# A change to a kernel

A Trainium2 kernel in Tile for eight cores. Each change is traced through the code before it is run; then its result is given, and at the end why.

## The inputs

From the reference program:

~~~python
kernel_name = 'mk_conv_preact_d1_conv_nchw256_r4_735293'
_drawn_inputs = setup_float32
def setup_float32(seed: int=0):
    np.random.seed(seed)
    _w = jnp.asarray
    def _rec_inputs():
        import jax
        import jax.numpy as jnp
        _gk = jax.random.key(0)
        x = -0.0002091 + 1 * jax.random.normal(jax.random.fold_in(_gk, 1), (32, 64, 56, 56), jnp.float32)
        return x
    x = _rec_inputs()
    def _L0_conv_setup():
        import jax, jax.numpy as jnp
        import numpy as np
        B, CIN, COUT, H, W, K, KH, KW = (32, 64, 64, 56, 56, 4, 3, 3)
        STRIDE, PAD = ((1, 1), [(1, 1), (1, 1)])
        key = jax.random.key(0)
        ks = jax.random.split(key, 8)
        s_w = 1.0 / np.sqrt(CIN * KH * KW)
        return {'x': jax.random.normal(ks[0], (B, CIN, H, W), jnp.float32), 'weight': jax.random.normal(ks[1], (K, COUT, CIN, KH, KW), jnp.float32) * s_w, 'bias': jax.random.normal(ks[2], (K, COUT), jnp.float32) * s_w, 'fc1_w': jax.random.normal(ks[3], (K, CIN), jnp.float32) / np.sqrt(CIN), 'fc1_b': jax.random.normal(ks[4], (K,), jnp.float32) * 0.01, 'fc2_w': jax.random.normal(ks[5], (K, K), jnp.float32) / np.sqrt(K), 'fc2_b': jax.random.normal(ks[6], (K,), jnp.float32) * 0.01}
    _L0_conv_all = _L0_conv_setup()
    _L0_conv_in = {k: v for k, v in _L0_conv_all.items() if k in ('weight', 'bias', 'fc1_w', 'fc1_b', 'fc2_w', 'fc2_b')}
    del _L0_conv_all
    return {'x': x, 'L0_conv_weight': _L0_conv_in['weight'], 'L0_conv_bias': _L0_conv_in['bias'], 'L0_conv_fc1_w': _L0_conv_in['fc1_w'], 'L0_conv_fc1_b': _L0_conv_in['fc1_b'], 'L0_conv_fc2_w': _L0_conv_in['fc2_w'], 'L0_conv_fc2_b': _L0_conv_in['fc2_b']}
def setup_float32(seed=0):
    import zlib
    import numpy as np
    out = dict(_drawn_inputs(seed))
    spreads = {}
    factors = {'L0_conv_bias': 3.014,
     'L0_conv_fc1_w': 8.0,
     'L0_conv_fc1_b': 8.0,
     'L0_conv_fc2_w': 8.0,
     'L0_conv_fc2_b': 8.0}
    for name, (base, spread) in spreads.items():
        noise = np.random.default_rng([zlib.crc32(name.encode()), seed]).standard_normal(out[name].shape)
        drawn = base * np.exp(spread * noise) if base else spread * noise
        out[name] = jnp.asarray(drawn.astype(out[name].dtype))
    for name, factor in factors.items():
        out[name] = (out[name] * factor).astype(out[name].dtype)
    return out
def setup_inputs():
    return {k: jnp.asarray(v).astype(jnp.bfloat16) for k, v in setup_float32(0).items()}
~~~

## The kernel

This version passes the check below.

~~~python
import numpy as np
from concourse import bass, mybir
from concourse.libnrt import ArmIdentity
from concourse.kernels.custom_comms.operand import get_peer_info
F32 = mybir.dt.float32
BF16 = mybir.dt.bfloat16
ALU = mybir.AluOpType
ACTF = mybir.ActivationFunctionType
AX = mybir.AxisListType
ET = mybir.EngineType
EPS = 1e-5
UNITS = 4
W = 56
ROWS = [[5, 7, 8, 8], [7, 7, 7, 7], [7, 7, 7, 7], [7, 7, 7, 7]]
CHUNKS = [(u, sum(rs[:i]), r) for u, rs in enumerate(ROWS) for i, r in enumerate(rs)]
TAPS = [(dy, dx) for dx in (0, -1, 1) for dy in (0, -1, 1)]
def input_shard_spec():
    return {"x": (("core_a", "core_b", "hbm"), None, None, None)}
def _consts():
    c = np.arange(128) % 64
    n = 28 * W
    g = (c[:, None] // 2 == c[None, :] // 2).astype(np.float32) / (4 * n)
    same = (c[:, None] == c[None, :]).astype(np.float32) / (2 * n)
    eye = np.eye(128, 4, dtype=np.float32)
    return np.ascontiguousarray(np.concatenate([g, same - g, eye], axis=1))
def _eye():
    c = np.arange(128) % 64
    return (c[:, None] == np.arange(64)[None, :]).astype(np.float32)
def flat(a):
    return a.rearrange("p a b -> p (a b)")
def kernel(tc, ins, outs):
    nc = tc.nc
    x, out = ins["x"], outs[0]
    w, cb = ins["L0_conv_weight"], ins["L0_conv_bias"]
    f1w, f1b = ins["L0_conv_fc1_w"], ins["L0_conv_fc1_b"]
    f2w, f2b = ins["L0_conv_fc2_w"], ins["L0_conv_fc2_b"]
    o = out.rearrange("(r u) c (h y) w -> u r h c (y w)", r=8, h=2)
    xv = x.rearrange("u c y w -> u c (y w)")
    gtab = nc.inline_tensor(_consts())
    etab = nc.inline_tensor(_eye())
    cores = {a.logical: a.pa for a in (ArmIdentity(k, n=128) for k in range(128))}
    with (
        tc.sbuf_pool(name="sb", bufs=1) as sb,
        tc.psum_pool(name="pc", bufs=3) as pc,
        tc.psum_pool(name="pa", bufs=3) as pa,
        tc.psum_pool(name="ps", bufs=1) as ps,
    ):
        xr = [sb.tile([128, 30, W], BF16, name=f"xr{u}") for u in range(UNITS)]
        xn = [sb.tile([128, 30, W], BF16, name=f"xn{u}") for u in range(UNITS)]
        kt = sb.tile([128, 260], F32, name="kt")
        eye = sb.tile([128, 64], F32, name="eye")
        wt = sb.tile([128, 2, 576], BF16, name="wt")
        row = sb.tile([1, 4, 4], BF16, name="row")
        row2 = sb.tile([1, 4], BF16, name="row2")
        rowb = sb.tile([1, 4], BF16, name="rowb")
        f1 = sb.tile([4, 64], BF16, name="f1")
        bt = sb.tile([4, 64], BF16, name="bt")
        land = [sb.tile([128, 8, r * W], BF16, name=f"land{k}") for k, (u, q, r) in enumerate(CHUNKS)]
        warm = sb.tile([128, 256], BF16, name="warm")
        gm, dm = kt[:, 0:128], kt[:, 128:256]
        class Batch:
            def __init__(s, us):
                s.us, s.n = us, len(us)
                t = lambda name, shape, dt=F32: sb.tile(shape, dt, name=f"{name}_{us[0]}")
                n = s.n
                s.P = 2
                s.st = t("st", [128, 2, n, 2] if n > 1 else [128, 2, 2])
                s.me = t("me", [128, 2, n])
                s.nv = t("nv", [128, n])
                s.d = t("d", [128, n])
                s.lnv = t("lnv", [128, n])
                s.rstd = t("rstd", [128, n])
                s.pooled = t("pooled", [64, n])
                s.lt = t("lt", [128, n, 4, 5])
                s.lg = t("lg", [128, n, 4])
                s.nmx = t("nmx", [128, n])
                s.e = t("e", [128, n, 4])
                s.s = t("s", [128, n])
                s.r = t("r", [128, n])
                s.at = t("at", [128, n, 4])
                s.ab = t("ab", [128, n, 4])
                s.am = t("am", [128, 2, n, 64], BF16)
                s.aggb = t("aggb", [128, n])
                s.wd = t("wd", [128, 9, n, 128], BF16)
                s.junk = t("junk", [128, 28, W], BF16)
                s.junk2 = t("junk2", [128, 28, W], BF16)
            def slot(s, q, i, part):
                return s.st[:, part, q : q + 1] if s.n == 1 else s.st[:, q, i, part : part + 1]
        b0, b1 = Batch([0]), Batch([1, 2, 3])
        units = {u: (b, i) for b in (b0, b1) for i, u in enumerate(b.us)}
        with tc.manual_schedule(engines={ET.PE, ET.DVE, ET.Activation, ET.SP, ET.Pool}):
            def half(u, r0, r1, engs):
                for h, eng in enumerate(engs):
                    lo, hi = (r0, r1 + (r1 == 28)) if h == 0 else (r0 - (r0 == 0), r1)
                    eng.dma_start(
                        out=flat(xr[u][64 * h : 64 * h + 64, 1 + lo : 1 + hi, :]),
                        in_=xv[u, :, (28 * h + lo) * W : (28 * h + hi) * W],
                    )
            nc.vector.memset(warm[:], 0.0)
            half(0, 0, 28, (nc.sync, nc.sync))
            nc.scalar.preload_act_table_set("natural_log_exp_and_others")
            nc.sync.dma_start(out=kt[:], in_=gtab[:])
            nc.sync.dma_start(out=row[0:1, :, :], in_=f2w.rearrange("(a j) k -> a j k", a=1))
            nc.sync.dma_start(out=f1[:], in_=f1w[:, :])
            nc.sync.dma_start(out=rowb[0:1, :], in_=f1b.rearrange("(a j) -> a j", a=1))
            nc.sync.dma_start(out=row2[0:1, :], in_=f2b.rearrange("(a j) -> a j", a=1))
            nc.sync.dma_start(out=wt[:], in_=w.rearrange("(j k) o i a b -> (k o) j (i a b)", j=2))
            nc.sync.dma_start(out=eye[:], in_=etab[:])
            nc.sync.dma_start(out=bt[:], in_=cb[:, :])
            for u in range(1, UNITS):
                half(u, 0, 28, (nc.sync, nc.sync))
            pid = nc.sync.partition_id()
            ones = sb.tile([1, 128], BF16, name="ones")
            nc.gpsimd.memset(b0.st[:], 0.0)
            for u in range(UNITS):
                nc.gpsimd.memset(xr[u][0:64, 0:1, :], 0.0)
                nc.gpsimd.memset(xr[u][64:128, 29:30, :], 0.0)
            nc.gpsimd.memset(ones[:], 1.0)
            e4 = sb.tile([4, 6], BF16, name="e4")
            for c in range(3):
                nc.gpsimd.tensor_copy(
                    e4[:, 2 * c : 2 * c + 2], kt[0:4, 256:260].rearrange("p (b a) -> p a b", b=2)[:, c % 2, :]
                )
            nc.gpsimd.memset(b1.st[:], 0.0)
            for b in (b0, b1):
                nc.gpsimd.memset(b.wd[0:64, :, :, 64:128], 0.0)
                nc.gpsimd.memset(b.wd[64:128, :, :, 0:64], 0.0)
            dummy = pa.tile([128, 512], F32, name="ag")
            def heat(count, cols):
                for _ in range(count):
                    nc.tensor.matmul(
                        dummy[:, 0:cols], warm[:, 0:128], warm[:, 0:cols], start=True, stop=True, skip_group_check=True
                    )
            def vsum(b, u, part, r0, r1):
                i = b.us.index(u)
                nc.vector.tensor_scalar(
                    flat(b.junk[:, r0:r1, :]), flat(xr[u][:, 1 + r0 : 1 + r1, :]), 1.0, 0.0, ALU.mult, ALU.add,
                    accum_out=b.slot(0, i, part),
                )
            def vsq(b, u, part, r0, r1):
                i = b.us.index(u)
                a = flat(xr[u][:, 1 + r0 : 1 + r1, :])
                nc.vector.scalar_tensor_tensor(
                    flat(b.junk[:, r0:r1, :]), a, 1.0, a, ALU.mult, ALU.mult, accum_out=b.slot(1, i, part)
                )
            def asq(b, u, part, r0, r1):
                i = b.us.index(u)
                nc.scalar.activation(
                    flat(b.junk2[:, r0:r1, :]), flat(xr[u][:, 1 + r0 : 1 + r1, :]), ACTF.Square,
                    accum_out=b.slot(1, i, part),
                )
            def moments_first(b):
                mm = lambda d, l, r, first, last: nc.tensor.matmul(d, l, r, start=first, stop=last, skip_group_check=True)
                pst = ps.tile([128, 64], F32, name="pst")
                pd = pa.tile([128, 512], F32, name="ag")
                b.pd = pd[:, 0:1]
                mm(pst[:, 0:2], gm, b.st[:, 0], True, False)
                heat(1, 128)
                mm(pst[:, 0:2], gm, b.st[:, 1], False, True)
                mm(pd[:, 0:1], dm, b.st[:, 1, 0:1], True, True)
                nc.vector.tensor_scalar(b.nv[:], pst[:, 0:1], pst[:, 0:1], pst[:, 1:2], ALU.mult, ALU.subtract)
                nc.vector.tensor_scalar(b.nv[:], b.nv[:], 0.0, EPS, ALU.min, ALU.subtract)
                nc.scalar.activation(b.lnv[:], b.nv[:], ACTF.Ln, scale=-1.0)
                nc.scalar.activation(b.rstd[:], b.lnv[:], ACTF.Exp, scale=-0.5)
                nc.vector.tensor_copy(b.me[:, 0], pst[:, 0:1])
            def moments(b):
                n, P = b.n, b.P
                pst = ps.tile([128, 64], F32, name="pst")
                pd = pa.tile([128, 512], F32, name="ag")
                nc.tensor.matmul(
                    pst[:, 0 : 2 * n * P], gm, b.st[:].rearrange("p a b c -> p (a b c)"), start=True, stop=True, skip_group_check=True
                )
                nc.tensor.matmul(
                    pd[:, 0 : n * P], dm, b.st[:, 0].rearrange("p b c -> p (b c)"), start=True, stop=True, skip_group_check=True
                )
                nc.vector.tensor_reduce(
                    b.me[:].rearrange("p a b -> p (a b)"),
                    pst[:, 0 : 2 * n * P].rearrange("p (a c) -> p a c", c=P), AX.X, ALU.add,
                )
                nc.vector.tensor_tensor(b.nv[:], b.me[:, 0], b.me[:, 0], ALU.mult)
                nc.vector.tensor_tensor(b.nv[:], b.nv[:], b.me[:, 1], ALU.subtract)
                nc.vector.tensor_scalar(b.nv[:], b.nv[:], 0.0, EPS, ALU.min, ALU.subtract)
                nc.scalar.activation(b.lnv[:], b.nv[:], ACTF.Ln, scale=-1.0)
                nc.scalar.activation(b.rstd[:], b.lnv[:], ACTF.Exp, scale=-0.5)
                nc.vector.tensor_reduce(
                    b.d[:], pd[:, 0 : n * P].rearrange("p (a c) -> p a c", c=P), AX.X, ALU.add
                )
                b.pd = b.d
            def norm(u, r0, r1):
                b, i = units[u]
                nc.vector.tensor_scalar(
                    flat(xn[u][:, r0:r1, :]), flat(xr[u][:, r0:r1, :]),
                    b.me[:, 0, i : i + 1], b.rstd[:, i : i + 1], ALU.subtract, ALU.mult,
                )
                if r0 == 0:
                    nc.vector.memset(xn[u][0:64, 0:1, :], 0.0)
                if r1 == 30:
                    nc.vector.memset(xn[u][64:128, 29:30, :], 0.0)
            def hidden(b):
                nc.vector.tensor_tensor(b.pooled[:], b.pd[0:64], b.rstd[0:64], ALU.mult)
                b.z = ps.tile([128, 64], F32, name="sp")
                for i in range(b.n):
                    zz = b.z[:, 4 * i : 4 * i + 4]
                    nc.tensor.matmul(zz, ones[:], rowb[:], start=True, stop=False, skip_group_check=True)
                    nc.tensor.matmul(
                        zz, b.pooled[:, i : i + 1].broadcast_to([64, 128]), f1T[:], start=False, stop=True, skip_group_check=True
                    )
            def logits(b):
                for i in range(b.n):
                    nc.vector.scalar_tensor_tensor(
                        b.lt[:, i, :, 0:4], b.z[:, 4 * i : 4 * i + 4].unsqueeze(1).broadcast_to([128, 4, 4]), 0.0,
                        rep[:, 0:16].rearrange("p (a b) -> p a b", b=4), ALU.max, ALU.mult,
                    )
                nc.vector.tensor_reduce(b.lg[:], b.lt[:], AX.X, ALU.add)
                nc.vector.tensor_reduce(b.nmx[:], b.lg[:], AX.X, ALU.max, negate=True)
                for i in range(b.n):
                    nc.scalar.activation(b.e[:, i], b.lg[:, i], ACTF.Exp, bias=b.nmx[:, i : i + 1])
            def fold(b):
                n = b.n
                if n == 1:
                    nc.vector.tensor_tensor(
                        b.am[:, :, 0], eye[:].unsqueeze(1).broadcast_to([128, 2, 64]),
                        b.e[:, 0, 0:2].unsqueeze(2).broadcast_to([128, 2, 64]), ALU.mult,
                    )
                nc.vector.tensor_reduce(b.s[:], b.e[:], AX.X, ALU.add)
                nc.vector.reciprocal(b.r[:], b.s[:])
                if n > 1:
                    nc.vector.tensor_tensor(b.at[:], b.e[:], b.r[:].unsqueeze(2).broadcast_to([128, n, 4]), ALU.mult)
                    for j in range(2):
                        nc.vector.tensor_tensor(
                            b.am[:, j], eye[:].unsqueeze(1).broadcast_to([128, n, 64]),
                            b.at[:, :, j : j + 1].broadcast_to([128, n, 64]), ALU.mult,
                        )
            def bias(b):
                n = b.n
                if n == 1:
                    nc.vector.scalar_tensor_tensor(b.ab[:, 0], b.e[:, 0], b.r[:], rep[:, 20:24], ALU.mult, ALU.mult, accum_out=b.aggb[:])
                else:
                    nc.vector.tensor_tensor(b.ab[:], b.at[:], rep[:, 20:24].unsqueeze(1).broadcast_to([128, n, 4]), ALU.mult)
                    nc.vector.tensor_reduce(b.aggb[:], b.ab[:], AX.X, ALU.add)
            def aggregate(b):
                n = b.n
                step = 3 if n == 1 else 2
                for t0 in range(0, 9, step):
                    m = min(step, 9 - t0)
                    ag = pa.tile([128, 512], F32, name="ag")
                    for i in range(m):
                        dy, dx = TAPS[t0 + i]
                        tap = (dy + 1) * 3 + dx + 1
                        for j in range(2):
                            lw = wt[:, j, :].rearrange("p (i t) -> p t i", t=9)[:, tap, :]
                            for h in range(2):
                                nc.tensor.matmul(
                                    ag[64 * h : 64 * h + 64, 64 * n * i : 64 * n * (i + 1)], lw,
                                    b.am[:, j].rearrange("p a b -> p (a b)"), start=(j == 0), stop=(j == 1), skip_group_check=True,
                                )
                    v = lambda h: ag[64 * h : 64 * h + 64, 0 : 64 * n * m].rearrange("p (t f) -> p t f", f=64)
                    d = lambda h: b.wd[64 * h : 64 * h + 64, t0 : t0 + m, :, 64 * h : 64 * h + 64].rearrange("p t n f -> p (t n) f")
                    for h in range(2):
                        if t0 // step % 2 == 0:
                            if n == 1:
                                nc.vector.tensor_scalar(d(h), v(h), b.r[64 * h : 64 * h + 64], None, ALU.mult)
                            else:
                                nc.vector.tensor_copy(d(h), v(h))
                        else:
                            nc.scalar.activation(d(h), v(h), ACTF.Copy, scale=b.r[64 * h : 64 * h + 64] if n == 1 else 1.0)
            accs = {}
            def conv(k):
                u, q, rows = CHUNKS[k]
                b, i = units[u]
                acc = pc.tile([128, 8, W], F32, name="acc")
                accs[k] = acc
                for n, (dy, dx) in enumerate(TAPS):
                    r0 = q + 1 + dy
                    ow = slice(max(0, -dx), W - max(0, dx))
                    iw = slice(max(0, dx), W + min(0, dx))
                    nc.tensor.matmul(
                        acc[:, 0:rows, ow], b.wd[:, n, i, :], xn[u][:, r0 : r0 + rows, iw],
                        start=(n == 0), stop=(n == 8), skip_group_check=True,
                    )
            def evac(k):
                u, q, rows = CHUNKS[k]
                b, i = units[u]
                nc.vector.scalar_tensor_tensor(
                    land[k][:, 0, :], flat(accs.pop(k)[:, 0:rows, :]), b.aggb[:, i : i + 1],
                    flat(xr[u][:, 1 + q : 1 + q + rows, :]), ALU.add, ALU.add,
                )
            heat(18, 256)
            asq(b0, 0, 1, 0, 25)
            vsq(b0, 0, 0, 25, 28)
            vsum(b0, 0, 1, 0, 28)
            moments_first(b0)
            sp = ps.tile([128, 64], F32, name="sp")
            mm = lambda d, l, r: nc.tensor.matmul(d, l, r, start=True, stop=True, skip_group_check=True)
            for h in range(2):
                for c in range(2):
                    p, a = slice(64 * h, 64 * h + 64), (c + h) % 2
                    mm(sp[p, 8 * c : 8 * c + 8], ones[:, 0:64], row[:].rearrange("p (b a) k -> p a b k", b=2)[:, a])
                    mm(sp[p, 16 + 2 * c : 18 + 2 * c], ones[:, 0:64], row2[:].rearrange("p (b a) -> p a b", b=2)[:, a])
            mm(sp[0:64, 24:28], f1[:], e4[:, 0:4].rearrange("p (a b) -> p b a", b=2))
            rep = sb.tile([128, 24], F32, name="rep")
            nc.vector.tensor_copy(rep[:, 0:20], sp[:, 0:20])
            f1T = sb.tile([64, 4], F32, name="f1T")
            nc.vector.tensor_copy(f1T[:], sp[0:64, 24:28])
            for b in (b0, b1):
                for i in range(b.n):
                    nc.gpsimd.tensor_copy(b.lt[:, i, :, 4:5], rep[:, 16:20].unsqueeze(2))
            heat(2, 128)
            hidden(b0)
            norm(0, 0, 9)
            heat(10, 128)
            logits(b0)
            norm(0, 9, 17)
            fold(b0)
            aggregate(b0)
            norm(0, 17, 30)
            sp2 = ps.tile([128, 64], F32, name="sp")
            mm(sp2[0:64, 0:4], bt[:], e4[:, 0:4])
            mm(sp2[64:128, 0:4], bt[:], e4[:, 2:6])
            conv(0)
            conv(1)
            nc.vector.tensor_copy(rep[:, 20:24], sp2[:, 0:4])
            bias(b0)
            asq(b1, 1, 0, 0, 28)
            vsum(b1, 1, 0, 0, 28)
            asq(b1, 2, 0, 0, 28)
            asq(b1, 3, 0, 0, 14)
            evac(0)
            vsum(b1, 2, 0, 0, 28)
            vsum(b1, 3, 0, 0, 28)
            evac(1)
            vsq(b1, 3, 1, 14, 28)
            conv(2)
            moments(b1)
            conv(3)
            hidden(b1)
            norm(1, 0, 30)
            logits(b1)
            evac(2)
            fold(b1)
            evac(3)
            aggregate(b1)
            bias(b1)
            for k in range(4, 16):
                conv(k)
                if k in (5, 8):
                    norm(2 if k == 5 else 3, 0, 30)
                evac(k)
        K = len(CHUNKS)
        with tc.collective(replica_groups=[list(range(8))], shared_outs=[t[:, 1:8, :] for t in land], sems=K) as cc:
            for arm in tc.SwitchCoreId([ET.Pool], n=128):
                rank = arm.logical % 8
                base = arm.logical - rank
                if rank == 0:
                    cc.wait_entry_barrier(synchronizes=[t[:, 1:8, :] for t in land])
                    arrivals = sum(
                        get_peer_info(cores[base + s], arm.pa).peer_dma_mask.bit_count() for s in range(1, 8)
                    )
                    for k in range(K):
                        cc.wait_inc(cc.sems[k], arrivals, acquire=[land[k][:, 1:8, :]])
                else:
                    to = get_peer_info(arm.pa, cores[base])
                    for k in range(K):
                        cc.remote_dma(
                            land[k][:, rank, :],
                            land[k][:, 0, :],
                            remote_sem=cc.sems[k],
                            pid=to.peer_pid,
                            routing_id=to.peer_routing_id,
                            dma_engine_mask=to.peer_dma_mask,
                        )
        with tc.If(pid == 0):
            for k, (u, q, rows) in enumerate(CHUNKS):
                f = slice(q * W, (q + rows) * W)
                for lo in (0, 1) if k == 0 else (0,):
                    for h in range(2):
                        hi = 1 if k == 0 and lo == 0 else 8
                        nc.sync.dma_start(
                            out=o[u, lo:hi, h, :, f].rearrange("r c f -> c r f"), in_=land[k][64 * h : 64 * h + 64, lo:hi, :]
                        )
~~~

## The check

Each version is built for the chip and then run in the instruction-level simulator with its race detector on. The run must end, and the outputs must be finite and agree with the reference within bounds. A version can fail by a data race, a semaphore race, a deadlock, NaN or inf, wrong values, a read of memory that it has not written, or a refusal by the build. The simulator fills memory that was never written with NaN and refuses most reads of bytes that still belong to an earlier tile. Tile gives a tile its slot at its first write; tiles of one tag take their slots in the order in which the code first writes them, while other ready work may be reordered; a deadlock over slots is found when the kernel is built.

## Change 1, to the kernel above

~~~diff
--- before.py
+++ after.py
@@ -11,7 +11,7 @@
 EPS = 1e-5
 UNITS = 4
 W = 56
-ROWS = [[5, 7, 8, 8], [7, 7, 7, 7], [7, 7, 7, 7], [7, 7, 7, 7]]
+ROWS = [[5, 9], [7, 7], [7, 7], [7, 7]]
 CHUNKS = [(u, sum(rs[:i]), r) for u, rs in enumerate(ROWS) for i, r in enumerate(rs)]
 TAPS = [(dy, dx) for dx in (0, -1, 1) for dy in (0, -1, 1)]
 def input_shard_spec():
@@ -25,7 +25,7 @@
     return np.ascontiguousarray(np.concatenate([g, same - g, eye], axis=1))
 def _eye():
     c = np.arange(128) % 64
-    return (c[:, None] == np.arange(64)[None, :]).astype(np.float32)
+    return (c[:, None] == np.arange(64)[None, :]).astype(mybir.dt.np(BF16))
 def flat(a):
     return a.rearrange("p a b -> p (a b)")
 def kernel(tc, ins, outs):
@@ -34,28 +34,29 @@
     w, cb = ins["L0_conv_weight"], ins["L0_conv_bias"]
     f1w, f1b = ins["L0_conv_fc1_w"], ins["L0_conv_fc1_b"]
     f2w, f2b = ins["L0_conv_fc2_w"], ins["L0_conv_fc2_b"]
-    o = out.rearrange("(r u) c (h y) w -> u r h c (y w)", r=8, h=2)
+    o = out.rearrange("(r u) c (h b y) w -> u r h b c (y w)", r=8, h=2, b=2)
     xv = x.rearrange("u c y w -> u c (y w)")
     gtab = nc.inline_tensor(_consts())
     etab = nc.inline_tensor(_eye())
     cores = {a.logical: a.pa for a in (ArmIdentity(k, n=128) for k in range(128))}
     with (
         tc.sbuf_pool(name="sb", bufs=1) as sb,
-        tc.psum_pool(name="pc", bufs=3) as pc,
+        tc.psum_pool(name="pc", bufs=4) as pc,
         tc.psum_pool(name="pa", bufs=3) as pa,
         tc.psum_pool(name="ps", bufs=1) as ps,
     ):
         xr = [sb.tile([128, 30, W], BF16, name=f"xr{u}") for u in range(UNITS)]
         xn = [sb.tile([128, 30, W], BF16, name=f"xn{u}") for u in range(UNITS)]
         kt = sb.tile([128, 260], F32, name="kt")
-        eye = sb.tile([128, 64], F32, name="eye")
+        eye = sb.tile([128, 64], BF16, name="eye")
         wt = sb.tile([128, 2, 576], BF16, name="wt")
+        wo = sb.tile([128, 2, 9, 64], BF16, name="wo")
         row = sb.tile([1, 4, 4], BF16, name="row")
         row2 = sb.tile([1, 4], BF16, name="row2")
         rowb = sb.tile([1, 4], BF16, name="rowb")
         f1 = sb.tile([4, 64], BF16, name="f1")
         bt = sb.tile([4, 64], BF16, name="bt")
-        land = [sb.tile([128, 8, r * W], BF16, name=f"land{k}") for k, (u, q, r) in enumerate(CHUNKS)]
+        land = [sb.tile([128, 8, 2, r * W], BF16, name=f"land{k}") for k, (u, q, r) in enumerate(CHUNKS)]
         warm = sb.tile([128, 256], BF16, name="warm")
         gm, dm = kt[:, 0:128], kt[:, 128:256]
         class Batch:
@@ -81,13 +82,13 @@
                 s.ab = t("ab", [128, n, 4])
                 s.am = t("am", [128, 2, n, 64], BF16)
                 s.aggb = t("aggb", [128, n])
-                s.wd = t("wd", [128, 9, n, 128], BF16)
+                s.wd = t("wd", [128, 9, n, 64], BF16)
                 s.junk = t("junk", [128, 28, W], BF16)
                 s.junk2 = t("junk2", [128, 28, W], BF16)
             def slot(s, q, i, part):
                 return s.st[:, part, q : q + 1] if s.n == 1 else s.st[:, q, i, part : part + 1]
-        b0, b1 = Batch([0]), Batch([1, 2, 3])
-        units = {u: (b, i) for b in (b0, b1) for i, u in enumerate(b.us)}
+        bs = b0, b1, b2 = Batch([0]), Batch([1]), Batch([2, 3])
+        units = {u: (b, i) for b in bs for i, u in enumerate(b.us)}
         with tc.manual_schedule(engines={ET.PE, ET.DVE, ET.Activation, ET.SP, ET.Pool}):
             def half(u, r0, r1, engs):
                 for h, eng in enumerate(engs):
@@ -121,11 +122,9 @@
                 nc.gpsimd.tensor_copy(
                     e4[:, 2 * c : 2 * c + 2], kt[0:4, 256:260].rearrange("p (b a) -> p a b", b=2)[:, c % 2, :]
                 )
-            nc.gpsimd.memset(b1.st[:], 0.0)
-            for b in (b0, b1):
-                nc.gpsimd.memset(b.wd[0:64, :, :, 64:128], 0.0)
-                nc.gpsimd.memset(b.wd[64:128, :, :, 0:64], 0.0)
-            dummy = pa.tile([128, 512], F32, name="ag")
+            for b in (b1, b2):
+                nc.gpsimd.memset(b.st[:], 0.0)
+            dummy = pc.tile([128, 512], F32, name="acc")
             def heat(count, cols):
                 for _ in range(count):
                     nc.tensor.matmul(
@@ -155,7 +154,6 @@
                 pd = pa.tile([128, 512], F32, name="ag")
                 b.pd = pd[:, 0:1]
                 mm(pst[:, 0:2], gm, b.st[:, 0], True, False)
-                heat(1, 128)
                 mm(pst[:, 0:2], gm, b.st[:, 1], False, True)
                 mm(pd[:, 0:1], dm, b.st[:, 1, 0:1], True, True)
                 nc.vector.tensor_scalar(b.nv[:], pst[:, 0:1], pst[:, 0:1], pst[:, 1:2], ALU.mult, ALU.subtract)
@@ -186,19 +184,23 @@
                     b.d[:], pd[:, 0 : n * P].rearrange("p (a c) -> p a c", c=P), AX.X, ALU.add
                 )
                 b.pd = b.d
-            def norm(u, r0, r1):
+            def norm(u, part):
                 b, i = units[u]
+                if part is None or part == 2:
+                    r = slice(0 if part is None else 28, 30)
+                    v = lambda t: flat(t[u][:, r, :])
+                else:
+                    v = lambda t: t[u][:, 0:28, :].rearrange("p (b r) w -> p b (r w)", b=2)[:, :, 392 * part : 392 * part + 392]
                 nc.vector.tensor_scalar(
-                    flat(xn[u][:, r0:r1, :]), flat(xr[u][:, r0:r1, :]),
-                    b.me[:, 0, i : i + 1], b.rstd[:, i : i + 1], ALU.subtract, ALU.mult,
-                )
-                if r0 == 0:
+                    v(xn), v(xr), b.me[:, 0, i : i + 1], b.rstd[:, i : i + 1], ALU.subtract, ALU.mult,
+                )
+                if part in (None, 0):
                     nc.vector.memset(xn[u][0:64, 0:1, :], 0.0)
-                if r1 == 30:
+                if part in (None, 2):
                     nc.vector.memset(xn[u][64:128, 29:30, :], 0.0)
             def hidden(b):
                 nc.vector.tensor_tensor(b.pooled[:], b.pd[0:64], b.rstd[0:64], ALU.mult)
-                b.z = ps.tile([128, 64], F32, name="sp")
+                b.z = pa.tile([128, 512], F32, name="ag")
                 for i in range(b.n):
                     zz = b.z[:, 4 * i : 4 * i + 4]
                     nc.tensor.matmul(zz, ones[:], rowb[:], start=True, stop=False, skip_group_check=True)
@@ -240,57 +242,60 @@
                     nc.vector.tensor_reduce(b.aggb[:], b.ab[:], AX.X, ALU.add)
             def aggregate(b):
                 n = b.n
-                step = 3 if n == 1 else 2
-                for t0 in range(0, 9, step):
-                    m = min(step, 9 - t0)
+                for g in range(3):
                     ag = pa.tile([128, 512], F32, name="ag")
-                    for i in range(m):
-                        dy, dx = TAPS[t0 + i]
+                    for i in range(3):
+                        dy, dx = TAPS[3 * g + i]
                         tap = (dy + 1) * 3 + dx + 1
                         for j in range(2):
-                            lw = wt[:, j, :].rearrange("p (i t) -> p t i", t=9)[:, tap, :]
                             for h in range(2):
                                 nc.tensor.matmul(
-                                    ag[64 * h : 64 * h + 64, 64 * n * i : 64 * n * (i + 1)], lw,
+                                    ag[64 * h : 64 * h + 64, 64 * n * i : 64 * n * (i + 1)], wo[:, j, tap, :],
                                     b.am[:, j].rearrange("p a b -> p (a b)"), start=(j == 0), stop=(j == 1), skip_group_check=True,
                                 )
-                    v = lambda h: ag[64 * h : 64 * h + 64, 0 : 64 * n * m].rearrange("p (t f) -> p t f", f=64)
-                    d = lambda h: b.wd[64 * h : 64 * h + 64, t0 : t0 + m, :, 64 * h : 64 * h + 64].rearrange("p t n f -> p (t n) f")
-                    for h in range(2):
-                        if t0 // step % 2 == 0:
-                            if n == 1:
-                                nc.vector.tensor_scalar(d(h), v(h), b.r[64 * h : 64 * h + 64], None, ALU.mult)
-                            else:
-                                nc.vector.tensor_copy(d(h), v(h))
-                        else:
-                            nc.scalar.activation(d(h), v(h), ACTF.Copy, scale=b.r[64 * h : 64 * h + 64] if n == 1 else 1.0)
+                    v = ag[:, 0 : 192 * n]
+                    d = b.wd[:, 3 * g : 3 * g + 3].rearrange("p t n f -> p (t n f)")
+                    scale = b.r[:] if n == 1 else 1.0
+                    if g % 2 == 0:
+                        nc.vector.tensor_scalar(d, v, scale, None, ALU.mult)
+                    else:
+                        nc.scalar.activation(d, v, ACTF.Copy, scale=scale)
             accs = {}
+            def residual(k):
+                u, q, rows = CHUNKS[k]
+                accs[k] = [pc.tile([128, 9, W], F32, name="acc") for h in range(2)]
+                for h in range(2):
+                    for b in range(2):
+                        r0 = 14 * b + q + 1
+                        nc.tensor.matmul(
+                            accs[k][h][64 * b : 64 * b + 64, 0:rows, :], eye[64 * h : 64 * h + 64, :],
+                            xr[u][64 * h : 64 * h + 64, r0 : r0 + rows, :], start=True, stop=False, skip_group_check=True,
+                        )
             def conv(k):
                 u, q, rows = CHUNKS[k]
-                b, i = units[u]
-                acc = pc.tile([128, 8, W], F32, name="acc")
-                accs[k] = acc
+                bb, i = units[u]
                 for n, (dy, dx) in enumerate(TAPS):
-                    r0 = q + 1 + dy
                     ow = slice(max(0, -dx), W - max(0, dx))
                     iw = slice(max(0, dx), W + min(0, dx))
-                    nc.tensor.matmul(
-                        acc[:, 0:rows, ow], b.wd[:, n, i, :], xn[u][:, r0 : r0 + rows, iw],
-                        start=(n == 0), stop=(n == 8), skip_group_check=True,
-                    )
+                    for h in range(2):
+                        for b in range(2):
+                            r0 = 14 * b + q + 1 + dy
+                            nc.tensor.matmul(
+                                accs[k][h][64 * b : 64 * b + 64, 0:rows, ow], bb.wd[64 * h : 64 * h + 64, n, i, :],
+                                xn[u][64 * h : 64 * h + 64, r0 : r0 + rows, iw], start=False, stop=(n == 8), skip_group_check=True,
+                            )
             def evac(k):
                 u, q, rows = CHUNKS[k]
                 b, i = units[u]
-                nc.vector.scalar_tensor_tensor(
-                    land[k][:, 0, :], flat(accs.pop(k)[:, 0:rows, :]), b.aggb[:, i : i + 1],
-                    flat(xr[u][:, 1 + q : 1 + q + rows, :]), ALU.add, ALU.add,
-                )
+                top, bottom = accs.pop(k)
+                nc.scalar.activation(land[k][:, 0, 0, :], flat(top[:, 0:rows, :]), ACTF.Identity, bias=b.aggb[:, i : i + 1])
+                nc.vector.tensor_scalar(land[k][:, 0, 1, :], flat(bottom[:, 0:rows, :]), b.aggb[:, i : i + 1], None, ALU.add)
             heat(18, 256)
             asq(b0, 0, 1, 0, 25)
             vsq(b0, 0, 0, 25, 28)
             vsum(b0, 0, 1, 0, 28)
             moments_first(b0)
-            sp = ps.tile([128, 64], F32, name="sp")
+            sp = pa.tile([128, 512], F32, name="ag")
             mm = lambda d, l, r: nc.tensor.matmul(d, l, r, start=True, stop=True, skip_group_check=True)
             for h in range(2):
                 for c in range(2):
@@ -302,68 +307,83 @@
             nc.vector.tensor_copy(rep[:, 0:20], sp[:, 0:20])
             f1T = sb.tile([64, 4], F32, name="f1T")
             nc.vector.tensor_copy(f1T[:], sp[0:64, 24:28])
-            for b in (b0, b1):
+            for b in bs:
                 for i in range(b.n):
                     nc.gpsimd.tensor_copy(b.lt[:, i, :, 4:5], rep[:, 16:20].unsqueeze(2))
-            heat(2, 128)
+            for j in range(2):
+                nc.scalar.copy(wo[:, j], wt[:, j, :].rearrange("p (i t) -> p t i", t=9))
+            heat(8, 128)
             hidden(b0)
-            norm(0, 0, 9)
-            heat(10, 128)
+            norm(0, 0)
+            residual(0)
+            residual(1)
+            heat(4, 128)
             logits(b0)
-            norm(0, 9, 17)
+            norm(0, 1)
             fold(b0)
             aggregate(b0)
-            norm(0, 17, 30)
-            sp2 = ps.tile([128, 64], F32, name="sp")
+            norm(0, 2)
+            sp2 = pa.tile([128, 512], F32, name="ag")
             mm(sp2[0:64, 0:4], bt[:], e4[:, 0:4])
             mm(sp2[64:128, 0:4], bt[:], e4[:, 2:6])
             conv(0)
-            conv(1)
             nc.vector.tensor_copy(rep[:, 20:24], sp2[:, 0:4])
             bias(b0)
-            asq(b1, 1, 0, 0, 28)
+            asq(b1, 1, 0, 0, 14)
+            conv(1)
+            evac(0)
+            asq(b1, 1, 1, 14, 28)
             vsum(b1, 1, 0, 0, 28)
-            asq(b1, 2, 0, 0, 28)
-            asq(b1, 3, 0, 0, 14)
-            evac(0)
-            vsum(b1, 2, 0, 0, 28)
-            vsum(b1, 3, 0, 0, 28)
+            moments_first(b1)
             evac(1)
-            vsq(b1, 3, 1, 14, 28)
-            conv(2)
-            moments(b1)
-            conv(3)
+            norm(1, None)
             hidden(b1)
-            norm(1, 0, 30)
+            residual(2)
             logits(b1)
-            evac(2)
+            asq(b2, 2, 0, 0, 28)
             fold(b1)
-            evac(3)
             aggregate(b1)
             bias(b1)
-            for k in range(4, 16):
+            vsum(b2, 2, 0, 0, 28)
+            conv(2)
+            residual(3)
+            vsum(b2, 3, 0, 0, 28)
+            evac(2)
+            conv(3)
+            asq(b2, 3, 0, 0, 28)
+            evac(3)
+            moments(b2)
+            norm(2, None)
+            hidden(b2)
+            norm(3, None)
+            residual(4)
+            logits(b2)
+            fold(b2)
+            aggregate(b2)
+            bias(b2)
+            for k in range(4, 8):
                 conv(k)
-                if k in (5, 8):
-                    norm(2 if k == 5 else 3, 0, 30)
+                if k < 7:
+                    residual(k + 1)
                 evac(k)
         K = len(CHUNKS)
-        with tc.collective(replica_groups=[list(range(8))], shared_outs=[t[:, 1:8, :] for t in land], sems=K) as cc:
+        with tc.collective(replica_groups=[list(range(8))], shared_outs=[t[:, 1:8] for t in land], sems=K) as cc:
             for arm in tc.SwitchCoreId([ET.Pool], n=128):
                 rank = arm.logical % 8
                 base = arm.logical - rank
                 if rank == 0:
-                    cc.wait_entry_barrier(synchronizes=[t[:, 1:8, :] for t in land])
+                    cc.wait_entry_barrier(synchronizes=[t[:, 1:8] for t in land])
                     arrivals = sum(
                         get_peer_info(cores[base + s], arm.pa).peer_dma_mask.bit_count() for s in range(1, 8)
                     )
                     for k in range(K):
-                        cc.wait_inc(cc.sems[k], arrivals, acquire=[land[k][:, 1:8, :]])
+                        cc.wait_inc(cc.sems[k], arrivals, acquire=[land[k][:, 1:8]])
                 else:
                     to = get_peer_info(arm.pa, cores[base])
                     for k in range(K):
                         cc.remote_dma(
-                            land[k][:, rank, :],
-                            land[k][:, 0, :],
+                            land[k][:, rank],
+                            land[k][:, 0],
                             remote_sem=cc.sems[k],
                             pid=to.peer_pid,
                             routing_id=to.peer_routing_id,
@@ -372,9 +392,10 @@
         with tc.If(pid == 0):
             for k, (u, q, rows) in enumerate(CHUNKS):
                 f = slice(q * W, (q + rows) * W)
-                for lo in (0, 1) if k == 0 else (0,):
+                for lo, hi in ((0, 1), (1, 8)) if k == 0 else ((0, 8),):
                     for h in range(2):
-                        hi = 1 if k == 0 and lo == 0 else 8
-                        nc.sync.dma_start(
-                            out=o[u, lo:hi, h, :, f].rearrange("r c f -> c r f"), in_=land[k][64 * h : 64 * h + 64, lo:hi, :]
-                        )
+                        for b in range(2):
+                            nc.sync.dma_start(
+                                out=o[u, lo:hi, h, b, :, f].rearrange("r c f -> c r f"),
+                                in_=land[k][64 * b : 64 * b + 64, lo:hi, h, :],
+                            )
~~~

### Trace

1. Hunks in order.
- `ROWS` becomes two chunks a unit: `CHUNKS` has 8 entries, rows 5, 9, then 7, 7.
- `_eye`, `eye`: bf16.
- `o` gains a block axis `b`; `pc` bufs 3 to 4; `wo` is new; `land[k]` is `[128, 8, 2, r*W]`.
- `wd` is `[128, 9, n, 64]`; the batches are [0], [1], [2, 3]; the memsets of `wd` go.
- `dummy` moves from `pa` tag `ag` to `pc` tag `acc`.
- `moments_first` loses a heat; `norm` takes parts; `z`, `sp`, `sp2` move to `pa` tag `ag`.
- `aggregate`: three groups of three taps, from `wo`.
- `residual` is new and allocates the two `acc` tiles of a chunk; `conv` accumulates on them; `evac` is split between ScalarE and VectorE.
- The issue sequence, collective slices and output DMAs are rewritten.

2. Shapes and chunks. Each unit half has 28 rows, taken as two blocks of 14: 5+9 = 14, 7+7 = 14. An `acc` tile is 9·56·4 = 2016 B, under one 2048 B bank. A 9-row matmul has 504 columns, under 512. PSUM: 4 (`pc`) + 3 (`pa`) + 1 (`ps`, only `pst` left) = 8 banks. It fits.

3. SBUF. `land` is 8 tiles summing 8·2·56·56·2 = 100352 B, since 4 units of 14 rows give 56. `xr` and `xn` are 26880 B, six junk tiles 18816 B, `wd` 9·4·64·2 = 4608 B, `wo` and `wt` 4608 B. The sum is about 155 KB, far below roughly 208 KiB.

4. Do the removed `wd` memsets leave unwritten bytes? Now `wd` has no off-diagonal blocks. `d = b.wd[:, 3 * g : 3 * g + 3]` for g = 0, 1, 2 covers all 9 taps on 128 partitions. Covered.

5. `norm` parts for unit 0: part 0 writes rows 0–6 and 14–20, part 1 rows 7–13 and 21–27, part 2 rows 28–29. `conv(0)` (q=0, 5 rows) reads rows 0–6 and 14–20; `conv(1)` (q=5, 9 rows) reads rows 5–15 and 19–29. All are written before they are read, and the padding rows are reset in parts 0 and 2.

6. Row tiles in one bank? In `residual` and `conv`, h selects both the SBUF half and the tile `accs[k][h]`, so row tile 0 writes one bank and row tile 64 another. Blocks b are column tiles in different quadrants. The Trainium skill's PSUM page says that `first_mm` clears the bank only on the quadrants written, so the two `start=True` residual matmuls in a bank do not clear each other, and `conv` with `start=False` adds, edges included. Operands are bf16 with matching 64-partition starts.

7. `pa` slots: first writes run pd(b0), sp, z(b0), three `ag`, sp2. pd is released by the `pooled` product, sp by its two copies, z by `logits`. Each release precedes the next need; a fourth tile never needs to be alive with three held by later work. Nothing blocks here.

8. `pc` slots, bufs=4. Does `dummy` still hold one when the residuals start? Its first write is `heat(18, 256)`: slot 0. Then `heat(8, 128)`. `residual(0)` first-writes two tiles: slots 1 and 2. `residual(1)` first-writes its h=0 tile: slot 3. Its h=1 tile is the fifth `acc` tile and needs a release.

9. Candidates for that release:
- `dummy`: its last accessors are the matmuls of `heat(4, 128)`, written after `residual(1)` on PE.
- `residual(0)`'s tiles: released by `evac(0)`, which needs `conv(0)`, later on PE.
- `residual(1)`'s h=0 tile: released by `evac(1)`, later still.
All releases depend on PE instructions behind the waiting matmul.

10. Could `heat(4)` run ahead of the waiting matmul? It has no data dependence on the residual, so a free reorder would release `dummy`. But the whole section sits in `tc.manual_schedule(engines={ET.PE, ET.DVE, ET.Activation, ET.SP, ET.Pool})`, which names PE, and the heats placed between other PE work make sense only if PE keeps the written order. With that order, the h=1 matmul of `residual(1)` waits for `heat(4)`, which stands behind it: a cycle over slots. The body of `manual_schedule` is not printed, so some doubt stays.

11. Later `pc` trips: `residual(2)` follows `evac(0)` and `evac(1)`; in the loop, `residual(k+1)` holds two tiles beside the two of k, and k−1 was evacuated. Four suffice there.

12. Statistics of b1. `moments_first` forms `mm(pd[:, 0:1], dm, b.st[:, 1, 0:1], True, True)`: it reads the sum only from part 1. For b0, `vsum(b0, 0, 1, 0, 28)` puts the sum there. For b1, `vsum(b1, 1, 0, 0, 28)` puts it in part 0, and part 1 of q=0 holds the zero of `nc.gpsimd.memset(b.st[:], 0.0)`. The mean and variance are right, since both parts are accumulated into `pst`. But pd is 0, so `pooled` is 0 for unit 1, and its attention comes from the biases alone.

13. Size of that: a channel mean over 3136 values is about 0.018; over 64 channels with fc1 weights of order 1 it shifts a hidden value by about 0.14, and fc2 entries of order 4 shift logits by some tenths. Finite, and probably visible in a quarter of the outputs.

14. Tail: `land[k][:, rank]` has the shape of `land[k][:, 0]`; K = 8 semaphores, one per chunk, each waited with the same `arrivals`. Output DMAs read partitions 64b, index h, matching `evac`'s top and bottom planes and `o`'s `h b`. Consistent.

15. Weighing: two faults. The slot cycle of steps 8–10 would be met when the kernel is built, before any value exists; it rests on PE keeping the written order. If PE work may move, the zero pooled value of step 12 is met next as wrong values. The forecast is a deadlock over the `acc` slots at the second tile of `residual(1)`.

Verdict before the run: it deadlocks (chance of passing: 4 in 100).

### Result

The version deadlocked.

~~~text
concourse.bass_interp.DeadlockException: Deadlock detected!
Tile acc_306 (needed by I-309, InstMatmult from kernel.py::270) is waiting for a slot of tag 'acc' (without tag= or offset=, a tile's tag is its name) of pool 'pc' (bufs=4); all of that tag's slots are held by acc_233, acc_299, acc_300, acc_305.
If the tiles on a line above must be live at the same time, raise bufs= for their tag or give some of them another tag.
Core 0, ins I-310, InstMatmult from kernel.py::270 deadlocked waiting for instruction I-309, InstMatmult from kernel.py::270 to start in instruction I-310
Core 0, ins I-311, InstMatmult from kernel.py::130 deadlocked waiting for instruction I-310, InstMatmult from kernel.py::270 to start in instruction I-311
Core 0, ins I-312, InstMatmult from kernel.py::130 deadlocked waiting for instruction I-311, InstMatmult from kernel.py::130 to start in instruction I-312
Core 0, ins I-313, InstMatmult from kernel.py::130 deadlocked waiting for instruction I-312, InstMatmult from kernel.py::130 to start in instruction I-313
Core 0, ins I-324, InstMatmult from kernel.py::252 deadlocked waiting for instruction I-314, InstMatmult from kernel.py::130 to start in instruction I-324
Core 0, ins I-325, InstMatmult from kernel.py::252 deadlocked waiting for instruction I-324, InstMatmult from kernel.py::252 to start in instruction I-325
Core 0, ins I-326, InstMatmult from kernel.py::252 deadlocked waiting for instruction I-324, InstMatmult from kernel.py::252 to start in instruction I-326
Core 0, ins I-327, InstMatmult from kernel.py::252 deadlocked waiting for instruction I-326, InstMatmult from kernels/tile_own_e
~~~

## Trying a fix

Steps 8 to 10 hold: `acc_306`, first written by I-309, is `residual(1)`'s second tile; `acc_233` is `dummy`, still held for `heat(4, 128)`, I-311 to I-314, behind it on PE. The message is cut at its end. Step 12 names a second fault, mended too.

~~~diff
--- before.py
+++ after.py
@@ -317,6 +317,6 @@
             norm(0, 0)
             residual(0)
+            heat(4, 128)
             residual(1)
-            heat(4, 128)
             logits(b0)
             norm(0, 1)
@@ -334,5 +334,5 @@
             evac(0)
             asq(b1, 1, 1, 14, 28)
-            vsum(b1, 1, 0, 0, 28)
+            vsum(b1, 1, 1, 0, 28)
             moments_first(b1)
             evac(1)
~~~

With `heat(4, 128)` ahead of `residual(1)`, every access of `dummy` precedes the fifth `acc` tile, so its slot comes free; PSUM stays at 8 banks. Later pairs wait only for evacuations of convolutions already issued. The sum of unit 1 now lies in part 1, where `moments_first` reads it for `pd`; mean and variance keep their totals. The remaining risk is a fault of the rewritten convolution or output path that the deadlock hid. Chance of passing: 85 in 100.

The patched version passed the check.

The run confirms that the two hunks together pass. It does not test either alone, so the value fault of unit 1 was never seen as wrong values; that hunk rests on the code. The patched version was not run on a chip. The swap cures the slot cycle for the check by order alone: nothing of the change is lost, except that the pair of `residual(1)` no longer precedes `heat(4, 128)`. The printed code shows no further place to mend.

## Why change 1 failed

A slot is freed only after its tile's last access, so some holder's last access must neither stand behind the waiting instruction on the same in-order engine nor depend, directly or through others, on the waiting instruction or on one behind it. The rule is read from code and message. Before the change `dummy` had a slot in `pa`, its last heat stood before the first `aggregate`, and each `conv` took a single `acc` tile.

The second fault has its own rule: a reader that takes one part of a split sum needs the whole sum in that part. `moments_first` reads `b.st[:, 1, 0:1]` for pd, while `pst` adds both parts and hides the misplacement. Before the change only b0 used `moments_first`, and its `vsum` wrote part 1.

On a chip. The build stops while the instructions are being ordered, so no program exists and nothing reaches a chip.

The trace in hindsight. Steps 8 to 10 decided the deadlock. Step 10 rested on the unprinted body of `tc.manual_schedule`; the message settles that doubt, since the PE matmuls behind the waiting one, the heats among them, each wait for an earlier one to start.

Step 13 is false in "a channel mean over 3136 values is about 0.018" as the size lost, and in "about 0.14". `dm` is `same - g`, so pd holds the channel mean less the mean of its pair of channels: about 0.018/√2 = 0.013 a channel, and about 8·0.013 = 0.10 in a hidden value.

The second fault, step 12, is real in the code, but no run met it: the deadlock came first, and the patched version puts the sum in part 1.

To carry over. When a scratch tile is moved to another tile's tag, or tiles are allocated earlier, count the tag's tiles live at each first write. Check that some holder's last access neither stands behind the waiting instruction on its in-order engine nor depends on that instruction or on one behind it. When a helper written for one batch is called for another, check that the second fills the part the helper reads.
